# A change to a kernel

A Trainium2 kernel in raw Bass. Each change is traced through the code before it is run; then its result is given, and at the end why.

## The inputs

From the reference program:

~~~python
kernel_name = 'mk_decoder_preln_d1_seqx_r8_495d3c'
~~~

The reference program's inputs, by name, type and shape:

~~~text
x: float32 [4, 256, 256]
ctx_512: float32 [4, 256, 64]
L0_attn_Wqkv: float32 [768, 256]
L0_attn_Wout: float32 [256, 256]
L0_xattn_Wq: float32 [64, 64]
L0_xattn_Wk: float32 [64, 64]
L0_xattn_gamma_raw: float32 []
L0_ffn_gate_w: float32 [256, 64]
L0_ffn_bias: float32 [64]
L0_ffn_w_gate: float32 [64, 256, 96]
L0_ffn_w_up: float32 [64, 256, 96]
L0_ffn_w_down: float32 [64, 96, 256]
L0_ffn_ws_gate: float32 [256, 96]
L0_ffn_ws_up: float32 [256, 96]
L0_ffn_ws_down: float32 [96, 256]
~~~

## The kernel

This version passes the check below. Parts that the changes do not touch are left out, as marked.

~~~python
from contextlib import ExitStack
import numpy as np
import concourse.bass as bass
from concourse import mybir
F32 = mybir.dt.float32
BF16 = mybir.dt.bfloat16
I32 = mybir.dt.int32
ALU = mybir.AluOpType
ACT = mybir.ActivationFunctionType
AX = mybir.AxisListType.X
P = 128
B, S, E = 4, 256, 256
T = B * S
NT = T // P
TPB = S // P
H, D = 16, 16
DC = 64
HC = 4
TOPA = max(1, int(S * 0.3))
NE, KE, FF = 64, 6, 96
NG, KG = 8, 4
CAP = 2 * (2 * 128 * KE // NE)
CP = 64
SCALE = 2.5
NP = NE // 2
EPG = 8
PPG = EPG // 2
NSM = NE // EPG
GROUPS = ((0, 2), (2, 4), (4, 6), (6, 8))
NG2 = len(GROUPS)
RA = 8
RP = 22
ROW = 3 * E // 2
SLOTS = NE * CAP
FAR = 16384
NX = 4
BUNDLES = [(0,), (1,)] + [(p, p + 1) for p in range(2, NP - 2, 2)] + [(NP - 2,), (NP - 1,)]
NB = len(BUNDLES)
HOME = [n for n, pairs in enumerate(BUNDLES) for _ in pairs]
NY = 8
NZ = 8
PIECES = [(t, slice(0, E)) for t in range(NT - 1)] + [(NT - 1, slice(0, E // 2)), (NT - 1, slice(E // 2, E))]
NQ = 4
NS = NP - NQ
WARM_IN, WARM = 10, 30
EPS = 1e-5
NEG = -1e30
TERMS_Q = (0, 0, 0, 1, 1, 2)
TERMS_K = (0, 1, 2, 0, 1, 0)
KT = len(TERMS_Q) * D
HPC = P // D
STEPS = [(step[:-1] if step[0] not in "FGZ" else step[0], int(step[-1] if step[0] not in "FGZ" else step[1:])) for step in """
    A1a0 X00 A1a1 X10 A1b0 A1c0 A2a0 A1d0 A1b1 A2b0 A2c0 A2d0 A1c1 X20 A2a1 A2b1 F2 A1a2 A2c1 F28 MT0 A2d1 U00 U10 A1d1
    F3 U20 A1b2 F1 A1c2 F11 U30 U40 A1a3 A1d2 U50 A2a2 MS0 MT1 F13 A2b2 U01 A2c2 A1b3 A2d2 F12 U11 A1c3 A2a3 U21 F5 U31
    ME0 F3 U41 A2b3 F2 A2c3 U51 MS1 A2d3 F6 ME1 F3 A1d3 MT2 F8 D1b0 R0 D1a0 U02 D1c0 F3 U12 D1d0 F4 U22 D1e0 F6 D1a1 U32
    D20 F2 U42 F3 U52 ME2 MS2 MT3 F8 U03 F6 D1b1 D1c1 G9 D3a0 D3b0 U13 V0 G18 U23 F4 D1d1 D1e1 U33 D1a2 G1 F3 U43 P0 D21
    G3 U53 G6 MS3 G44 ME3 D1b2 F1 G47 MT4 F18 G8 D3a1 G17 F9 G25 F7 G16 F32 D1c2 F8 G2 F36 G9 F24 G7 F38 G13 F34 G2 F12
    Z2 F6 G3 F58 G3 F16 G17 F7 G38 F9 G7 F9 G22 F8 G1 F17 G2 F25 G7 F8 G7 D3b1 F13 G20 F26 U04 G25 U14 G15 F6 G97 F25 G2
    F34 G2 F13 G11 F23 G7 Z5 G1 F15 G8 U24 G9 F4 G3 F40 Z5 F70 G6 R1 F4 G1 F21 G9 F24 G7 D1d2 F39 G3 F49 D1e2 F48 G3 F21
    U34 F18 G2 F77 U44 G3 F87 G4 F27 G2 D22 G6 F1 G24 F17 P1 F20 G1 F44 G14 F26 G2 F16 G4 Z1 F31 G5 F6 G5 F3 G2 F17 G4
    F55 U54 G5 F3 G6 F31 G13 F6 G1 F80 G3 F35 G8 F17 G2 F1 G26 F64 G4 F63 G14 F7 G5 F62 D3a2 G18 F41 ME4 G14 F4 G9 F4
    G17 F5 G12 F21 G62 F4 G8 F18 D1a3 G4 F13 G4 D1b3 F36 G6 F8 G6 F6 G5 F27 Z7 F5 G8 F19 G8 D3b2 F37 G8 F47 G11 F10 G7
    F23 G15 F2 G5 F36 D1c3 F48 G1 F108 G3 F60 G4 F38 G5 F1 G6 F7 G5 F16 G9 F27 G107 F29 R2 F5 G13 D1d3 Z1 F22 D1e3 F36
    G4 F27 G9 F7 Z2 F21 D23 G5 F1 Z1 F19 G10 F5 Z4 G4 F10 Z5 F50 G7 F10 G2 Z5 F10 G7 F6 G16 F6 G22 Z4 F25 Z2 F4 Z4 G4 F3
    Z10 F1 Z9 G3 F20 Z10 F11 G2 Z7 G3 F1 G2 F25 G9 Z4 G13 F26 Z1 G4 F47 G2 Z35 F23 Z3 F3 G3 F41 Z7 G11 F5 G7 F1 Z7 F6 Z1
    G2 F24 P2 F7 G10 Z6 F8 G5 F11 Z9 F3 G8 F3 Z4 F38 Z4 G13 F5 G17 F8 Z27 G13 F6 G1 Z9 G2 F3 Z2 F14 Z10 G1 F10 Z15 F4
    Z10 F9 MS4 Z7 G13 F1 G8 F1 Z11 F7 Z8 F15 G2 F18 G3 F4 G2 F19 G11 F4 Z16 F20 Z8 G5 F12 G4 F5 Z9 G5 Z16 F2 Z25 F22 Z3
    F31 Z16 D3a3 Z3 F10 Z10 G21 F19 Z23 F1 Z2 F30 Z8 G5 Z7 G5 F9 Z9 F130 Z1 G11 D3b3 F6 Z5 G4 F17 Z5 F16 G3 F23 Z6 F5 G7
    F45 G19 F11 G4 F3 Z10 F3 G4 Z32 F16 G6 F5 G15 Z14 F9 G4 F3 Z9 F45 Z2 F47 Z17 G13 Z6 F1 Z8 F17 Z6 G6 Z7 F20 G113 Z16
    F20 Z1 F5 Z19 F37 Z9 G13 F23 Z3 G2 F2 R3 G13 F14 G6 Z3 F12 G8 Z20
""".split()]
S_UNITS = [("S", 0, 0), ("S", 0, 1), ("S", 1, 0), ("S", 1, 1), ("S", 1, 2), ("S", 1, 3)]
T_UNITS = [("T", 1, 0), ("T", 0, 0), ("T", 0, 1), ("T", 1, 1), ("T", 0, 2), ("T", 0, 3)]
AREAS = {"gen": [], "proj": [], "unit": [], "out": []}
USES = {"A1b": ("gen", "xnT"), "A1d": ("gen", "v"), "D1a": ("gen", "aT"), "D1d": ("gen", "onT"), "D1e": ("gen", "att"),
        "D3a": ("gen", "x3T"), "D3b": ("gen", "lg"), "X0": ("proj", "QT"), "X1": ("proj", "KT"), "A1c": ("proj", "qk"), "D1b": ("proj", "otok"),
        "P": ("gen", "pos")}
NORMS = []
for _st, _b in STEPS:
    if _st in USES:
        AREAS[USES[_st][0]].append((USES[_st][1], _b))
    NORMS += {"A1a": [("ln1", _b)], "D1e": [("ln2", _b)], "D2": [("ln3", _b)]}.get(_st, [])
    if _st == "X2":
        AREAS["unit"] += [("sim", 0), ("sim", 1)]
    if _st == "MT" and _b >= 1:
        AREAS["gen"] += [("mT", _b - 1)]
        AREAS["out"] += [(0, _b - 1), (1, _b - 1)]
    if _st[0] == "U":
        _n = int(_st[1])
        AREAS["unit"] += [(T_UNITS[_n], _b - 1)] * (_b >= 1) + [(S_UNITS[_n], _b)] * (_b < B)
AREAS["unit"] += [("sg", 0), ("sg", 1), ("sd", 0)]
AREAS["gen"] += [("pos", NG2 - 1)]
AREAS["proj"] += [("sd", 1)]
def nth(area, name):
    return AREAS[area].index(name)
def decoder_kernel(nc, x, cosT, sinT, ctxT, wxT, wqkvT, woT, gamma, gate_w, bias, w_gu, w_dn, ws_gu, ws_dn, out):
    slot_dram = nc.dram_tensor("slot_rows", [SLOTS, ROW], F32, kind="Internal").ap()
    z_dram = nc.dram_tensor("expert_rows", [T * 8, E], F32, kind="Internal").ap()
    with ExitStack() as ctx:
        def sb(name, shape, dt=F32):
            return ctx.enter_context(nc.sbuf_tensor(name, shape, dt))
        def pb(name, shape):
            return ctx.enter_context(nc.psum_tensor(name, shape, F32))
        def sem(name):
            return ctx.enter_context(nc.semaphore(name))
        res = sb("res", [P, NT, E])
        rows = sb("rows", [P, NT, ROW])
        x3 = rows[:, :, 0:E]
        meta = rows[:, :, E:ROW].rearrange("p t (e v) -> p t e v", v=2)
        x3T = sb("x3T", [P, 2, T])
        adj = sb("adj", [P, NT, S])
        ring = sb("ring", [P, RA, 2, 2, 2, FF])
        ring_dn = sb("ring_dn", [P, RA, 2, E])
        identf = sb("identf", [P, P])
        identb = sb("identb", [P, P], BF16)
        tri = sb("tri", [P, P], BF16)
        ones = sb("ones", [P, P], BF16)
        gatew = sb("gatew", [P, 2, NE])
        wsgu = sb("wsgu", [P, 2, 2 * FF])
        wsdn = sb("wsdn", [FF, E])
        biasb = sb("biasb", [P, NE])
        slot_token = sb("slot_token", [P, NQ])
        row_tile = sb("row_tile", [P, NQ], I32)
        count = adj[:, 0:T // S, :].rearrange("p t s -> p (t s)")
        ebase = sb("ebase", [P, NE])
        tok8 = sb("tok8", [P, NT])
        keep = sb("keep", [P, 4, NE])
        mv = sb("mv", [P, 3, TPB, 2])
        st6 = sb("st6", [P, TPB, 6])
        rstd = sb("rstd", [P, 3, TPB])
        srs = sb("srs", [P, TPB])
        gam = sb("gam", [P, 4])
        blank = sb("blank", [P, ROW])
        zero = blank[:, 0:E]
        cexp = sb("cexp", [P, 2])
        shift = sb("shift", [P, 3, TPB])
        grow = sb("grow", [P, TPB])
        nmean = sb("nmean", [P, TPB])
        ARENA = 31744
        arena = sb("arena", [P, ARENA])
        at = {"attention": 0, "moe": 0}
        def cut(phase, *shape, dt=F32):
            n = int(np.prod(shape))
            words = n if dt != BF16 else (n + 1) // 2
            a = arena[:, at[phase]:at[phase] + words]
            at[phase] += words
            if dt != F32:
                a = a.bitcast(dt)
            names = "abcde"[:len(shape)]
            if len(shape) > 1:
                a = a.rearrange(f"p ({' '.join(names)}) -> p {' '.join(names)}",
                                **{k: v for k, v in zip(names[1:], shape[1:])})
            return a
        AT = "attention"
        wqkv = cut(AT, 2, 3 * E)
        cosb = cut(AT, S)
        sinb = cut(AT, S)
        xn = cut(AT, 2, TPB, E)
        xnT = cut(AT, 2, 2, S)
        qkc = cut(AT, 4, S)
        qks = cut(AT, 4, S)
        parts = [cut(AT, 3, 4, S, dt=BF16),
                 ring_dn[:, RA - 6:].rearrange("p r e n -> p (r e n)")[:, 0:6 * S].bitcast(BF16).rearrange("p (j a s) -> p j a s", j=3, a=4)]
        qst1, kst1 = cut(AT, H, S, dt=BF16), cut(AT, H, S, dt=BF16)
        simS = cut(AT, NT, S)
        work = cut(AT, 2, S)
        wo = cut(AT, 2, E)
        masks, masksT = cut(AT, P, dt=BF16), cut(AT, P, dt=BF16)
        sel = cut(AT, H, P, dt=BF16)
        late = ring[:, RA - 6:].rearrange("p r e c g f -> p (r e c g f)")[:, 0:H * S].bitcast(BF16).rearrange("p (a h s) -> p a h s", a=2, h=H)
        qst = [cut(AT, H, S, dt=BF16), qst1, late[:, 0]]
        kst = [cut(AT, H, S, dt=BF16), kst1, late[:, 1]]
        vaug = cut(AT, 3, TPB, H, 32)
        nmax = cut(AT, TPB, H)
        nmr = cut(AT, TPB, H)
        nmp = cut(AT, TPB, P, dt=BF16)
        nmT = cut(AT, S, dt=BF16)
        prob = cut(AT, 6, 1024)
        oT = cut(AT, 4, S)
        otok = cut(AT, TPB, E)
        onT = cut(AT, 2, S)
        rec = cut(AT, TPB, H)
        mix = otok
        best = cut(AT, 2, 8)
        ctxs = prob[:, 0, :]
        wx = prob[:, 1, 0:2 * P].rearrange("p (a b) -> p a b", a=2)
        cq = prob[:, 2, :]
        ck = prob[:, 3, :]
# ... lines 189 to 202 stand in the diff
        eout = cut(MO, NT, NE + 2)
        selb = cut(MO, 2 * NT - 1, NE, dt=BF16)
        wsel = cut(MO, NT, NE)
        wsum = cut(MO, NT)
        kept = cut(MO, NT, NE)
        goal = cut(MO, NT, NE)
        rank = cut(MO, NT, NE)
        top8 = cut(MO, NT, 8)
        place = cut(MO, NT, 8, dt=I32)
        assert at[MO] <= 7680
        xg = arena[:, 0:NX * PPG * ROW].rearrange("p (x q w) -> p x q w", x=NX, q=PPG)
        at[MO] = NX * PPG * ROW + PPG * (ROW + 4)
        base = at[MO]
        hot = arena[:, 0:NQ * T].rearrange("p (q t) -> p q t", q=NQ)
        ring2 = cut(MO, RP - RA, 2 * 2 * 2 * FF + 2 * E)
        hsh = cut(MO, T)
        yrow = cut(MO, NY, E)
        ssh = yrow[:, 0:T // E].rearrange("p a b -> p (a b)")
        rowi = cut(MO, NP, dt=I32)
        wslot = cut(MO, NP)
        xgT = cut(MO, 2, 2, 2, P)
        act = cut(MO, 2, 2, FF)
        hid = cut(MO, 2, 2, FF)
        hidT = cut(MO, 2, 2, P)
        assert at[MO] <= ARENA
        at[MO] = base + (NP - RP - RA) * (8 * FF + 2 * E)
        zin = cut(MO, NZ, KE, E)
        fin = cut(MO, NZ, E)
        unit = pb("unit", [P, 2, 1024])
        proj = pb("proj", [P, 1024])
        gen = pb("gen", [P, 512])
        outp = pb("outp", [P, 512])
        tail_area = [unit[:, 0, 0:512], unit[:, 0, 512:1024], unit[:, 1, 0:512], unit[:, 1, 512:1024],
                     proj[:, 0:512], proj[:, 512:1024], gen, outp]
        genb = gen[:, :].bitcast(BF16)
        x_in = [sem(f"x_in{b}") for b in range(B)]
        ctx_in, gamma_in, rope_in, wqkv_in, wo_in, moe_in = (sem(n) for n in ("ctx_in", "gamma_in", "rope_in", "wqkv_in", "wo_in", "moe_in"))
        stack_in = [sem(f"stack_in{b}") for b in range(B)]
        blank_out = sem("blank_out")
        placed = [sem(f"placed{k}") for k in range(KE)]
        z_zeroed = sem("z_zeroed")
        ring_in = [sem(f"ring_in{i}") for i in range(RP)]
        slots_in = [sem(f"slots_in{i}") for i in range(NX)]
        scattered = [sem(f"scattered{i}") for i in range(NY)]
        z_in = [sem(f"z_in{i}") for i in range(NZ)]
        out_done = [sem(f"out_done{i}") for i in range(NZ)]
        dve_step, act_step, pool_step = sem("dve_step"), sem("act_step"), sem("pool_step")
        full = {a: sem(f"{a}_full") for a in AREAS}
        free = {"gen": sem("gen_free"), "proj": sem("proj_free"), "out": sem("out_free"),
                "unit": [sem("unit_free0"), sem("unit_free1")]}
        ident_ready, pads_ready, const_ready, order_ready, pick_ready, moe_pads = (
            sem(n) for n in ("ident_ready", "pads_ready", "const_ready", "order_ready", "pick_ready", "moe_pads"))
        zero_ready, ones_ready = sem("zero_ready"), sem("ones_ready")
        gamma_sig, gamma_ready, vaug_ready = sem("gamma_sig"), sem("gamma_ready"), sem("vaug_ready")
        var_ready, norm_ready, spread_ready = sem("var_ready"), sem("norm_ready"), sem("spread_ready")
        xn_ready, shuffled, sin_done, roped, part0, rest_ready, part1, part2 = (
            sem(n) for n in ("xn_ready", "shuffled", "sin_done", "roped", "part0", "rest_ready", "part1", "part2"))
        shift_ready, sim_ready, adj_row = (sem(n) for n in ("shift_ready", "sim_ready", "adj_row"))
        x3_ready = sem("x3_ready")
        sel_ready, place_ready = sem("sel_ready"), sem("place_ready")
        sh_act = sem("sh_act")
        index_ready = sem("index_ready")
        xt_full, xt_free, gu_full, act_ready, hid_ready, ht_full, ht_free, y_full, y_free = (
            sem(n) for n in ("xt_full", "xt_free", "gu_full", "act_ready", "hid_ready", "ht_full", "ht_free",
                             "y_full", "y_free"))
        fin_ready, count_ready, hot_ready, last_full = (
            sem(n) for n in ("fin_ready", "count_ready", "hot_ready", "last_full"))
        def filled(eng, area, name):
            eng.wait_ge(full[area], nth(area, name) + 1)
        def emptied(eng, area, name):
            n = nth(area, name)
            if area == "unit":
                eng.wait_ge(free["unit"][n % 2], n // 2 + 1)
            else:
                eng.wait_ge(free[area], n + 1)
        def unit_free(name):
            return free["unit"][nth("unit", name) % 2]
        def unit_at(name):
            return unit[:, nth("unit", name) % 2, :]
        def gate_up_weights(p):
# ... lines 283 to 296 left out
        def _(sp):
# ... lines 298 to 311 left out
            sp.dma_start(biasb[:, :], bias.to_broadcast((P, NE))).then_inc(moe_in, 16)
# ... lines 313 to 324 left out
            for stage, b in STEPS:
                if stage == "A2d":
# ... lines 327 to 330 left out
                    if b == B - 1:
                        sp.wait_ge(zero_ready, 1)
                        sp.dma_start(slot_dram.rearrange("(a p) w -> p a w", p=P), blank[:, :].unsqueeze(1).broadcast_to((P, SLOTS // P, ROW))).then_inc(blank_out, 16)
                        zv = z_dram.rearrange("(t p k) n -> t p k n", p=P, k=8)
                        for t in range(NT):
                            sp.dma_start(zv[t, :, 0:KE, :], zero[:, :].unsqueeze(1).broadcast_to((P, KE, E))).then_inc(z_zeroed, 16)
# ... lines 337 to 367 left out
        def _(pe):
# ... lines 369 to 414 left out
            def s_unit(b, key):
                _, t, u = key
# ... lines 417 to 424 left out
            def t_unit(b, key):
                _, kt, u = key
# ... lines 427 to 512 left out
            def router(b):
# ... lines 514 to 516 left out
                for t in range(TPB):
                    for c in range(2):
                        g = TPB * b + t
                        last = mm(gen[:, t * NE:(t + 1) * NE], x3T[:, c, g * P:(g + 1) * P], gatew[:, c, :], start=(c == 0), stop=(c == 1))
# ... lines 521 to 536 left out
            def positions(n):
# ... lines 538 to 542 left out
                t0, t1 = GROUPS[n]
                for j in range(t1):
                    last = mm(gen[:, t0 * NE:t1 * NE], ones[:, :] if j else tri[:, :], sf[:, (NT - 1 - j + t0) * NE:(NT - 1 - j + t1) * NE], start=(j == 0), stop=(j == t1 - 1))
                last.then_inc(full["gen"], 1)
            def keep_clock(n, area=proj):
                for _ in range(n):
                    mm(area[:, 0:384], ones[:, :], ones[:, :].unsqueeze(1).broadcast_to((P, 3, P)), start=True, stop=True)
# ... lines 550 to 574 left out
            def hidden(n):
# ... lines 576 to 578 left out
                for j, _ in enumerate(BUNDLES[n]):
# ... lines 580 to 631 left out
        def _(sc):
# ... lines 633 to 720 left out
            def scores(b):
# ... lines 722 to 724 left out
                act_fn(score[:, TPB * b:TPB * b + TPB, :], gen[:, 0:TPB * NE].rearrange("p (t e) -> p t e", t=TPB), ACT.Sigmoid).then_inc(free["gen"], 1)
# ... lines 726 to 765 left out
        def _(gp):
# ... lines 767 to 777 left out
            def inverse_root(kind, b):
# ... lines 779 to 783 left out
                pool.tensor_scalar(nmean[:, :], mv[:, k, :, 0], -1.0, None, ALU.mult)
                link(pool.tensor_scalar(srs[:, :], mv[:, k, :, 1], EPS, None, ALU.add))
                link(pool.tensor_tensor(rstd[:, k, :], srs[:, :], cexp[:, 0:1].broadcast_to((P, TPB)), ALU.pow))
                if kind == "ln2":
                    link(pool.tensor_scalar(rstd[:, k, :], rstd[:, k, :], gam[:, 2:3], None, ALU.mult))
                    link(pool.tensor_scalar(grow[:, :], rstd[:, k, :], 1.0, None, ALU.add))
                pool.tensor_tensor(shift[:, k, :], nmean[:, :], rstd[:, k, :], ALU.mult).then_inc(norm_ready, 1)
                gp.wait_ge(norm_ready, n + 1)
            def constants():
# ... lines 793 to 797 left out
                link(pool.affine_select(out=masks, in_=masks, compare_op=ALU.is_ge, fill=NEG, base=0,
                                        pattern=[[-1, P]], channel_multiplier=1))
                link(pool.memset(masksT, 0.0))
                link(pool.affine_select(out=masksT, in_=masksT, compare_op=ALU.is_ge, fill=NEG, base=0,
# ... lines 802 to 810 left out
            def gamma_constants():
                gp.wait_ge(gamma_sig, 1)
                link(pool.tensor_scalar(gam[:, 2:3], gam[:, 1:2], -1.0, 1.0, ALU.mult, ALU.add))
                pool.tensor_scalar(gam[:, 3:4], gam[:, 1:2], 0.5, None, ALU.mult).then_inc(gamma_ready, 1)
# ... lines 815 to 826 left out
            def times_sin(b):
# ... lines 828 to 830 left out
                pool.tensor_tensor(qks, qks, sinb.unsqueeze(1).broadcast_to((P, 4, S)), ALU.mult).then_inc(sin_done, 1)
            def rope_sum(b):
                if b >= 1:
                    gp.wait_ge(sin_done, b + 1)
                    emptied(gp, "proj", ("qk", b))
                    pool.tensor_tensor(qkc, qkc, qks, ALU.add).then_inc(roped, 1)
# ... lines 837 to 848 left out
            def routing_constants(_):
# ... lines 850 to 852 left out
                link(pool.memset(gsum, NEG))
                link(pool.memset(gpick, NEG))
                link(pool.memset(epick, 3 * NEG))
                link(pool.memset(cand[:, :, NE:], 3 * NEG))
# ... lines 857 to 860 left out
            def place_rows(n):
                if n and len(placements) == NT * KE:
                    gp.wait_ge(blank_out, 16)
                for _ in range(min(n, len(placements))):
                    done = NT * KE - len(placements)
                    t, k = placements.pop(0)
                    if done < TPB * KE and done % 2 == 0 and 0 <= done // 2 - 1 < len(T_UNITS) - 1:
                        filled(gp, "unit", (T_UNITS[done // 2 - 1], B - 1))
                    gp.wait_ge(place_ready, [t0 <= t < t1 for t0, t1 in GROUPS].index(True) + 1)
                    pool.indirect_dma_start(out=slot_dram, out_offset=bass.IndirectOffsetOnAxis(ap=place[:, t, k:k + 1], axis=0),
# ... lines 871 to 886 left out
            def scatter(p):
                gp.wait_ge(y_free, p + 1)
                pool.indirect_dma_start(out=z_dram, out_offset=bass.IndirectOffsetOnAxis(ap=rowi[:, p:p + 1], axis=0),
# ... lines 890 to 897 left out
        def _(ve):
            steps = [0]
            v = nc.vector
            def mark(ins):
                steps[0] += 1
                ins.then_inc(dve_step, 1)
                return steps[0]
            def need(n):
                ve.wait_ge(dve_step, n)
            def link(ins):
                need(mark(ins))
            def adjacency():
                rounds = (TOPA - 1) // 8
                col = (TOPA - 1) % 8
                for t in range(0, NT, 2):
                    ve.wait_ge(sim_ready, t // 4 + 1)
                    last = [0, 0]
                    for r in range(rounds + 1):
                        for i in range(2):
                            if last[i]:
                                need(last[i])
                            last[i] = mark(v.max(best[:, i, :], simS[:, t + i, :] if r == 0 else work[:, i, :]))
                            yield t
                        for i in range(2):
                            if r < rounds:
                                need(last[i])
                                last[i] = mark(v.match_replace(work[:, i, :], best[:, i, :], simS[:, t + i, :] if r == 0 else work[:, i, :], NEG))
                                yield t
                    emptied(ve, "unit", ("sim", t // 4))
                    for i in range(2):
                        need(last[i])
                        ins = v.scalar_tensor_tensor(adj[:, t + i, :], simS[:, t + i, :], best[:, i, col:col + 1], adj[:, t + i, :], ALU.is_ge, ALU.mult)
                        if i == 0:
                            end = mark(ins)
                    ins.then_inc(adj_row, 1)
                    need(end)
                    ve.wait_ge(adj_row, t // TPB + 1)
                    yield t + 2
                while True:
                    yield NT
            filler = adjacency()
            at_tile = [0]
            def fill(n):
                for _ in range(n):
                    at_tile[0] = max(at_tile[0], next(filler))
            def stats(kind, b, src):
# ... lines 944 to 946 left out
                ends = [mark(v.bn_stats(st6[:, t, :], src[:, t, :])) for t in range(TPB)]
# ... lines 948 to 951 left out
                for t in range(TPB):
                    need(ends[t])
# ... lines 954 to 967 left out
            def rope_products(b):
# ... lines 969 to 974 left out
                if b == 0:
                    done = mark(ins)
                else:
                    ins.then_inc(shuffled, 1)
                v.tensor_tensor(qkc, pv, cosb.unsqueeze(1).broadcast_to((P, 4, S)), ALU.mult).then_inc(free["proj"], 1)
                if b == 0:
                    need(done)
                    v.tensor_tensor(qks, qks, sinb.unsqueeze(1).broadcast_to((P, 4, S)), ALU.mult).then_inc(sin_done, 1)
            def rope_sum(b):
                if b >= 1:
                    return
                ve.wait_ge(sin_done, b + 1)
                emptied(ve, "proj", ("qk", b))
                v.tensor_tensor(qkc, qkc, qks, ALU.add).then_inc(roped, 1)
            def first_rest(b):
                if b == 0:
                    ve.wait_ge(part0, 1)
                    v.tensor_tensor(qkc, qkc, parts[0][:, 0], ALU.subtract).then_inc(rest_ready, 1)
            def third_part(b):
                if b == 0:
                    ve.wait_ge(part1, 1)
                    v.tensor_tensor(parts[0][:, 2], qkc, parts[0][:, 1], ALU.subtract).then_inc(part2, 1)
            def shifts_turned(b):
                if b >= 1:
                    filled(ve, "gen", ("mT", b - 1))
                    if b >= 2:
                        filled(ve, "unit", (T_UNITS[-1], b - 2))
                    v.tensor_copy(nmT, genb[:, 0:S]).then_inc(free["gen"], 1)
            def maxima(i):
                def step(b):
                    if b == B:
                        return
                    key = S_UNITS[i]
                    _, t, u = key
                    n = P * (t + 1)
                    c = 1024 // n
                    filled(ve, "unit", (key, b))
                    v.tensor_reduce(nmax[:, t, c * u:c * u + c], unit_at((key, b)).rearrange("p (h k) -> p h k", k=n), axis=AX,
                                    op=ALU.max, negate=True).then_inc(unit_free((key, b)), 1)
                return step
            def shift_parts(b):
                if b == B:
                    return
                emptied(ve, "unit", (S_UNITS[-1], b))
                emptied(ve, "unit", (S_UNITS[-2], b))
                if b >= 1:
                    filled(ve, "gen", ("mT", b - 1))
                link(v.tensor_copy(nmp[:, :, 0:H], nmax))
                link(v.tensor_tensor(nmr, nmax, nmp[:, :, 0:H], ALU.subtract))
                link(v.tensor_copy(nmp[:, :, H:2 * H], nmr))
                v.tensor_tensor(nmp[:, :, 2 * H:3 * H], nmr, nmp[:, :, H:2 * H], ALU.subtract).then_inc(shift_ready, 1)
            def add_transposed(b):
                filled(ve, "gen", ("aT", b))
                v.tensor_tensor(adj_of(b), adj_of(b), gen[:, :].rearrange("p (t e) -> p t e", t=TPB), ALU.add).then_inc(free["gen"], 1)
            def head_average(b):
                filled(ve, "proj", ("otok", b))
                ov = proj[:, :].rearrange("p (t h d) -> p t h d", t=TPB, d=32)
                link(v.reciprocal(rec, ov[:, :, :, D]))
                if b >= 1:
                    filled(ve, "gen", ("onT", b - 1))
                v.tensor_tensor(otok.rearrange("p t (h d) -> p t h d", d=D), ov[:, :, :, 0:D],
                                rec.unsqueeze(3).broadcast_to((P, TPB, H, D)), ALU.mult).then_inc(free["proj"], 1)
            def attention_residual(b):
                filled(ve, "gen", ("att", b))
                v.tensor_tensor(rows_of(b), rows_of(b), gen[:, :].rearrange("p (t e) -> p t e", t=TPB), ALU.add).then_inc(free["gen"], 1)
                emptied(ve, "gen", ("att", b))
                stats("ln2", b, rows_of(b))
            def mixing(b):
                ve.wait_ge(norm_ready, NORMS.index(("ln2", b)) + 1)
                ve.wait_ge(spread_ready, b + 1)
                for t in range(TPB):
                    r = res[:, TPB * b + t, :]
                    end = mark(v.scalar_tensor_tensor(r, r, grow[:, t:t + 1], mix[:, t, :], ALU.mult, ALU.add))
                need(end)
                stats("ln3", b, rows_of(b))
            def routing(n):
                t0, t1 = GROUPS[n]
                nt = t1 - t0
                ts = slice(t0, t1)
                gs = slice(t0 * NG, t1 * NG)
                if n == 0:
                    ve.wait_ge(stack_in[B - 1], 16 * 2 * len(TERMS_Q))
                    filled(ve, "gen", ("v", B - 1))
                    ve.wait_ge(pick_ready, 1)
                emptied(ve, "gen", ("lg", (t1 - 1) // TPB))
                done = mark(v.tensor_tensor(sbias[:, ts], score[:, ts], biasb[:, :].unsqueeze(1).broadcast_to((P, nt, NE)), ALU.add))
# ... lines 1061 to 1087 stand in the diff
                    done = mark(v.max(gtop[:, t, :], gsum[:, t, 0:NG]))
                    yield
                need(done)
                done = mark(v.tensor_copy(gpick[:, ts, 0:KG], gtop[:, ts, 0:KG]))
                yield
                need(done)
                for t in range(t0, t1):
# ... lines 1095 to 1106 stand in the diff
                    done = mark(v.max(etop[:, t, :], cand[:, t, 0:NE]))
                    yield
                need(done)
                done = mark(v.tensor_copy(epick[:, ts, 0:KE], etop[:, ts, 0:KE]))
                yield
                need(done)
                for t in range(t0, t1):
                    done = mark(v.match_replace(eout[:, t, :], epick[:, t, :], cand[:, t, :], -NEG))
                    yield
                need(done)
                chosen = selb[:, NT - 1 + t0:NT - 1 + t1, :]
                v.tensor_scalar(chosen, eout[:, ts, 0:NE], -NEG / 10, None, ALU.is_ge).then_inc(sel_ready, 1)
                yield
                fl = lambda a: a.rearrange("p t e -> p (t e)")
                ve.wait_ge(sel_ready, n + 1)
                done = mark(v.tensor_tensor(wsel[:, ts], score[:, ts], chosen, ALU.mult))
                yield
                need(done)
                done = mark(v.reduce_sum(wsum[:, ts], wsel[:, ts], axis=AX))
                yield
                need(done)
                done = mark(v.reciprocal(wsum[:, ts], wsum[:, ts]))
                yield
                need(done)
                v.scalar_tensor_tensor(meta[:, ts, :, 0], wsel[:, ts], SCALE, wsum[:, ts].unsqueeze(2).broadcast_to((P, nt, NE)), ALU.mult, ALU.mult)
                yield
                filled(ve, "gen", ("pos", n))
                taken = gen[:, t0 * NE:t1 * NE].rearrange("p (t e) -> p t e", t=nt)
                held = mark(v.scalar_tensor_tensor(kept[:, ts], taken, float(CAP), chosen, ALU.is_lt, ALU.mult))
                yield
                aim = mark(v.scalar_tensor_tensor(goal[:, ts], taken, -float(PPG), ebase[:, :].unsqueeze(1).broadcast_to((P, nt, NE)), ALU.mult, ALU.add))
                yield
                need(aim)
                done = mark(v.tensor_tensor(goal[:, ts], goal[:, ts], kept[:, ts], ALU.mult))
                yield
                v.tensor_tensor_scan(fl(rank[:, ts]), fl(keep[:, 0:nt, :]), fl(kept[:, ts]), 0.0, ALU.mult, ALU.add).then_inc(free["gen"], 1)
                yield
                need(done)
                for t in range(t0, t1):
                    done = mark(v.max(top8[:, t, :], goal[:, t, :]))
                    yield
                emptied(ve, "gen", ("pos", n))
                v.tensor_tensor(meta[:, ts, :, 1], rank[:, ts], tok8[:, ts].unsqueeze(2).broadcast_to((P, nt, NE)), ALU.add)
                yield
                need(done)
                v.tensor_scalar(place[:, ts], top8[:, ts], -1.0, float(FAR), ALU.mult, ALU.add).then_inc(place_ready, 1)
                yield
            routers = [routing(n) for n in range(NG2)]
            router_at = [0]
            def route_next(n):
                router_at[0] = n
            def route_some(n):
                for _ in range(n):
                    next(routers[router_at[0]], None)
            def shared_hidden(n):
                ve.wait_ge(sh_act, n + 1)
                cols = slice(n * 512, (n + 1) * 512)
                v.tensor_tensor(hsh[0:FF, cols], ssh[0:FF, cols], unit_at(("sg", n))[0:FF, 512:1024], ALU.mult).then_inc(unit_free(("sg", n)), 1)
            def shared_add(n):
                area, of = (("unit", unit_at(("sd", 0))), ("proj", proj[:, :]))[n]
                filled(ve, area, ("sd", n))
                r = res[:, 4 * n:4 * n + 4, :].rearrange("p t e -> p (t e)")
                v.tensor_tensor(r, r, of, ALU.add).then_inc(free["proj"] if n else unit_free(("sd", 0)), 1)
            def slot_meta(g):
                ve.wait_ge(slots_in[g % NX], 32 * (g // NX + 1))
                if g == 0:
                    ve.wait_ge(moe_pads, 1)
                cols = slice(PPG * g, PPG * (g + 1))
                for e in range(2):
                    first = (g % NX) * PPG * ROW + E + 2 * (EPG * g + e)
                    some = arena[CP * e:CP * e + CAP, first:first + PPG * (ROW + 4)].rearrange("p (q w) -> p q w", q=PPG)
                    v.tensor_copy(wslot[CP * e:CP * e + CAP, cols], some[:, :, 0])
                    ins = v.tensor_copy(rowi[CP * e:CP * e + CAP, cols], some[:, :, 1])
                ins.then_inc(index_ready, 1)
            def last_tokens():
                g = NSM - 1
                ve.wait_ge(slots_in[g % NX], 32 * (g // NX + 1))
                ve.wait_ge(count_ready, 1)
                need(mark(v.memset(row_tile[:, :], FAR)))
                for e in range(2):
                    first = (g % NX) * PPG * ROW + E + 2 * (EPG * g + e)
                    some = arena[CP * e:CP * e + CAP, first:first + PPG * (ROW + 4)].rearrange("p (q w) -> p q w", q=PPG)
                    end = mark(v.tensor_copy(row_tile[CP * e:CP * e + CAP, :], some[:, :, 1]))
                need(end)
                need(mark(v.tensor_scalar(row_tile[:, :], row_tile[:, :], 3, None, ALU.arith_shift_right)))
                need(mark(v.tensor_copy(slot_token[:, :], row_tile[:, :])))
# ... lines 1193 to 1208 left out
            for _ in routers[NG2 - 1]:
# ... lines 1210 to 1214 left out
            for m in range(NB + 3):
# ... lines 1216 to 1224 left out
                if 0 <= m - 1 < NB:
# ... lines 1226 to 1231 left out
                    v.tensor_tensor(hid[:, n % 2, 0:k, :], act[:, n % 2, 0:k, :], gates[:, :, FF:2 * FF], ALU.mult).then_inc(hid_ready, 1)
# ... lines 1233 to 1247 left out
            for i, (t, cols) in enumerate(PIECES):
# ... lines 1249 to 1252 left out
                half = mark(v.tensor_tensor(z[:, 0:3, cols], z[:, 0:3, cols], z[:, 3:6, cols], ALU.add))
                need(half)
                pair = mark(v.tensor_tensor(z[:, 0, cols], z[:, 0, cols], z[:, 1, cols], ALU.add))
                ve.wait_ge(last_full, t + 1)
                rest = mark(v.tensor_tensor(z[:, 2, cols], z[:, 2, cols], tail_area[t][:, cols], ALU.add))
                need(rest)
                v.tensor_tensor(fin[:, i % NZ, cols], z[:, 0, cols], z[:, 2, cols], ALU.add).then_inc(fin_ready, 1)
def rope_tables():
    inv = 1.0 / np.float32(10000.0) ** (np.arange(0, D, 2, dtype=np.float32) / np.float32(D))
    ang = np.outer(np.arange(S, dtype=np.float32), inv.astype(np.float32)).astype(np.float32)
    ang = np.concatenate([ang, ang], axis=-1).T
    sign = np.where(np.arange(D) % 2 == 0, -1.0, 1.0).astype(np.float32)[:, None]
    cos, sin = np.cos(ang).astype(np.float32), (np.sin(ang) * sign).astype(np.float32)
    return np.repeat(cos, HPC, axis=0), np.repeat(sin, HPC, axis=0)
def kernel(x, ctx_512, L0_attn_Wqkv, L0_attn_Wout, L0_xattn_Wq, L0_xattn_Wk, L0_xattn_gamma_raw, L0_ffn_gate_w, L0_ffn_bias,
# ... lines 1268 to 1275 left out
    gu = _np.stack([a(L0_ffn_w_gate), a(L0_ffn_w_up)], axis=2).reshape(NP, 2, 2, P, 2, FF)
    ins = {
# ... lines 1278 to 1285 left out
        "bias": a(L0_ffn_bias).reshape(1, NE),
        "w_gu": gu.transpose(0, 3, 1, 2, 4, 5).reshape(NP, P, 8 * FF),
        "w_dn": a(L0_ffn_w_down).reshape(NP, 2, FF, E).transpose(0, 2, 1, 3).reshape(NP, FF, 2 * E),
        "ws_gu": _np.concatenate([a(L0_ffn_ws_gate), a(L0_ffn_ws_up)], axis=1),
# ... lines 1290 to 1301 left out
~~~

## The check

Each version is built for the chip and then run in the instruction-level simulator with its race detector on. The run must end, and the outputs must be finite and agree with the reference within bounds. A version can fail by a data race, a semaphore race, a deadlock, NaN or inf, wrong values, a read of memory that it has not written, or a refusal by the build. The simulator fills memory that was never written with NaN and refuses most reads of bytes that still belong to an earlier tile.

## Change 1, to the kernel above

~~~diff
--- before.py
+++ after.py
@@ -189,14 +189,12 @@
         MO = "moe"
         score = cut(MO, NT, NE)
         sbias = cut(MO, NT, NE)
-        hi1, lo1 = cut(MO, NT * NG, 4), cut(MO, NT * NG, 4)
-        hi2, lo2, ta2, tb2 = (cut(MO, NT * NG, 2) for _ in range(4))
-        hi3, lo3, ta3, tb3 = (cut(MO, NT * NG, 1) for _ in range(4))
+        hi, lo = cut(MO, NT * NG, 4), cut(MO, NT * NG, 4)
+        duo = cut(MO, NT * NG, 10)
         gsum = cut(MO, NT, 12)
         gtop = cut(MO, NT, 8)
         gpick = cut(MO, NT, 8)
         gout = cut(MO, NT, 12)
-        gpen = cut(MO, NT, NG)
         cand = cut(MO, NT, NE + 2)
         etop = cut(MO, NT, 8)
         epick = cut(MO, NT, 8)
@@ -1061,27 +1059,24 @@
                 yield
                 g8 = sbias[:, ts].rearrange("p t (g j) -> p (t g) j", j=NE // NG)
                 need(done)
-                hi = mark(v.tensor_tensor(hi1[:, gs], g8[:, :, 0:4], g8[:, :, 4:8], ALU.max))
-                yield
-                lo = mark(v.tensor_tensor(lo1[:, gs], g8[:, :, 0:4], g8[:, :, 4:8], ALU.min))
-                yield
-                for h, l, ho, lw, ta, tb, w in ((hi1, lo1, hi2, lo2, ta2, tb2, 2), (hi2, lo2, hi3, lo3, ta3, tb3, 1)):
-                    h, l, ho, lw, ta, tb = (a[:, gs] for a in (h, l, ho, lw, ta, tb))
-                    need(hi)
-                    hi_next = mark(v.tensor_tensor(ho, h[:, :, 0:w], h[:, :, w:2 * w], ALU.max))
-                    yield
-                    v.tensor_tensor(ta, h[:, :, 0:w], h[:, :, w:2 * w], ALU.min)
-                    yield
-                    need(lo)
-                    both = mark(v.tensor_tensor(tb, l[:, :, 0:w], l[:, :, w:2 * w], ALU.max))
-                    yield
-                    need(both)
-                    lo = mark(v.tensor_tensor(lw, ta, tb, ALU.max))
-                    hi = hi_next
-                    yield
-                tg = lambda a: a[:, gs].rearrange("p (t g) o -> p t (g o)", t=nt)
-                need(lo)
-                done = mark(v.tensor_tensor(gsum[:, ts, 0:NG], tg(hi3), tg(lo3), ALU.add))
+                high, low, sums = hi[:, gs], lo[:, gs], duo[:, gs]
+                top = mark(v.tensor_tensor(high, g8[:, :, 0:4], g8[:, :, 4:8], ALU.max))
+                yield
+                low_done = mark(v.tensor_tensor(low, g8[:, :, 0:4], g8[:, :, 4:8], ALU.min))
+                yield
+                need(top)
+                cross = sums[:, :, 4:8].rearrange("p g (i j) -> p g i j", j=2)
+                v.tensor_tensor(cross, high[:, :, 0:2].unsqueeze(3).broadcast_to((P, nt * NG, 2, 2)),
+                                high[:, :, 2:4].unsqueeze(2).broadcast_to((P, nt * NG, 2, 2)), ALU.add)
+                yield
+                near = high.rearrange("p g (i j) -> p g i j", j=2)
+                v.tensor_tensor(sums[:, :, 8:10], near[:, :, :, 0], near[:, :, :, 1], ALU.add)
+                yield
+                need(low_done)
+                done = mark(v.tensor_tensor(sums[:, :, 0:4], high, low, ALU.add))
+                yield
+                need(done)
+                done = mark(v.tensor_reduce(gsum[:, ts, 0:NG], sums.rearrange("p (t g) c -> p t g c", t=nt), axis=AX, op=ALU.max))
                 yield
                 need(done)
                 for t in range(t0, t1):
@@ -1095,12 +1090,10 @@
                     done = mark(v.match_replace(gout[:, t, :], gpick[:, t, :], gsum[:, t, :], -NEG))
                     yield
                 need(done)
-                done = mark(v.tensor_scalar(gpen[:, ts], gout[:, ts, 0:NG], -NEG / 10, NEG, ALU.is_lt, ALU.mult))
-                yield
-                need(done)
-                done = mark(v.tensor_tensor(cand[:, ts, 0:NE].rearrange("p t (g j) -> p t g j", g=NG),
-                                            sbias[:, ts].rearrange("p t (g j) -> p t g j", g=NG),
-                                            gpen[:, ts].unsqueeze(3).broadcast_to((P, nt, NG, NE // NG)), ALU.add))
+                for t in range(t0, t1):
+                    done = mark(v.scalar_tensor_tensor(cand[:, t, 0:NE].rearrange("p (g j) -> p g j", g=NG),
+                                                       gout[:, t, 0:NG].unsqueeze(2).broadcast_to((P, NG, NE // NG)), NEG / 2,
+                                                       sbias[:, t].rearrange("p (g j) -> p g j", g=NG), ALU.add, ALU.min))
                 yield
                 need(done)
                 for t in range(t0, t1):
~~~

### Trace

1. The diff, hunk by hunk.
 - Hunk 1 drops hi1..tb3 and gpen. It adds hi and lo, each [P, 64, 4], and duo [P, 64, 10], in the MO part of arena.
 - Hunk 2 replaces the pairwise top-two tree in `routing(n)` with sums into `duo` and a `tensor_reduce` max into gsum. Its marks go to dve_step, and the number of `yield`s changes.
 - Hunk 3 replaces gpen and the add into cand with a per-tile `scalar_tensor_tensor` on gout and sbias, with one `yield` after the loop.

2. Space. The old words were 256·2 + 128·4 + 64·4 + 64 (gpen) = 1344. The new words are 512 + 640 = 1152. The area shrinks, so `at[MO] <= 7680` holds.

3. Does `duo` hold every pair that can be the top two? high[i] = max(g[i], g[i+4]), and low[i] is the min.
 - Columns 0:4 are high[i]+low[i].
 - Columns 4:8 are high[0],high[1] against high[2],high[3].
 - Columns 8:10 are high0+high1 and high2+high3.
 That is 4 + 4 + 2 = 10 sums, all columns written. A top-two pair is either one (high, low) pair or two highs, and all six pairs of highs are there. The max is the same value as before.

4. Ordering inside hunk 2. `need(top)` precedes every read of high, and `need(low_done)` precedes the read of low. The cross and near writes carry no mark, but the later `sums[:, :, 0:4]` write is marked and `need(done)` follows it before the reduce. The Trainium skill calls VectorE's queue strict FIFO. The three writes touch different columns, and the marked one is the last of them, so its count stands behind both others. The operands are fp32 in SBUF on VectorE, and the broadcast shapes [P, nt*8, 2, 2] match. This closes.

5. Values in hunk 3. A picked group has gout = 1e30, and 1e30 - 5e29 = 5e29, so the min gives sbias. An unpicked group has a small gsum, so the result is about -5e29, below any real score. Four groups of eight leave 32 real candidates for the top 8. The pads at 3·NEG in cand and epick still match only each other. eout marks the same six. `done` is the last tile's mark, and dve_step counts cover the earlier ones. The values close.

6. What else rides on these blocks? The `yield`s are spent by `route_some(n)`, which calls `next(routers[...])` n times. The step table holds fixed G numbers, and `fill` takes F in the same style. STEPS is not in the diff. Does moving faster through `routing` reach a wait too early? The waits inside include `emptied(... "lg")`, `sel_ready` and `filled(ve, "gen", ("pos", n))`.

7. Count for n = 0, nt = 2, before the change: sbias 1; high and low 3; two tree levels of four yields 11; gsum 12; gtop 14; gpick 15; gout 17; gpen 18; cand 19; etop 21; epick 22; eout 24; chosen 25; wsel 26; wsum 27; reciprocal 28; meta 29. The 30th `next` meets `filled(ve, "gen", ("pos", 0))`.

8. The same count after the change: sbias 1; high, low, cross, near, sums and reduce bring it to 7; gtop 9; gpick 10; gout 12; cand 13; etop 15; epick 16; eout 18; chosen 19; wsel 20; wsum 21; reciprocal 22; meta 23. The 24th `next` meets the wait, six earlier.

9. The table after R0 reads, from its first G on, `G9 D3a0 D3b0 U13 V0 G18 U23 F4 D1d1 D1e1 U33 D1a2 G1 F3 U43 P0 D21 G3 U53`. The G total before P0 is 9 + 18 + 1 = 28. The old code arrives at P0 with 28 steps spent and meets the wait in the following `G3`, after P0 in the table. The new code meets it in `G18`, which covers steps 10 to 27, and so before U23, D1e1, U33, D1a2 and U43 on VectorE.

10. Can PE reach `positions(0)` without those VectorE stages? The full count is `nth("gen", ("pos", 0)) + 1`. AREAS is built in STEPS order, so onT 1 (D1d1), att 1 (D1e1) and aT 2 (D1a2) must all be filled before pos 0. gen is one [P, 512] PSUM buffer. att 1 is released by `attention_residual(1)` and aT 2 by `add_transposed(2)`, both on VectorE and both behind the blocked wait. aT 2 cannot be written over att 1 until that release.

11. A second chain gives the same result. In `unit`, each U step for b = 3 adds a T then an S entry, so every S lands on one parity. U23's S unit is freed by `maxima(2)` on VectorE, and U33's S unit needs that half. VectorE is held before U23, so PE cannot get past U33 to P0.

12. Could the wait be met some other way? full["gen"] is raised only as PE fills gen areas in order. The earlier fills give at most the index of the last one PE reached, below pos 0. The dispatch loops (lines 1193 to 1208 and PE's) are left out. The printed names `route_some`, `route_next` and `fill`, and the old margin of 28 steps against 30, fit the table being run in order on each engine.

13. Group 1 as a check of that reading. After R1 the G numbers are 1, 9, 7, 3, 3, 2, 3, 4, 2, with D22 next. The old 30th step falls in `G4` after U44, and the new 24th falls in `G2` before U44. U44 has b = B, so `maxima` returns at once and nothing is owed to PE. The passing code's early wait there is harmless, which agrees with the model. Group 0 is the one with real work behind the wait.

14. Weighing. The arithmetic, space and same-engine ordering close. Forecast: VectorE waits for pos 0 while PE waits for gen and for the unit half that only VectorE releases. This cycle follows from program order on every schedule. What keeps it from certainty is the unseen dispatch loop.

Verdict before the run: it deadlocks (chance of passing: 7 in 100).

### Result

The version deadlocked.

~~~text
DeadlockException: Deadlock detected!
simulate(): machine quiescent with 35 timeline(s) still parked — deadlock:
  core 0 I-1096: parked on SemWait { wait: SyncWait { sync_type: semaphore, id: 183, ant_name: Some("unit_free1"), wait_mode: sem_ge_imm, wait_value: Some(19), wait_reg: None }, receive_overhead_ns: 29 }
  core 0 I-143: parked on SemWait { wait: SyncWait { sync_type: semaphore, id: 177, ant_name: Some("unit_full"), wait_mode: sem_ge_imm, wait_value: Some(43), wait_reg: None }, receive_overhead_ns: 0 }
  core 0 I-2149: parked on SemWait { wait: SyncWait { sync_type: semaphore, id: 177, ant_name: Some("unit_full"), wait_mode: sem_ge_imm, wait_value: Some(41), wait_reg: None }, receive_overhead_ns: 8 }
[cut]
~~~

## Trying a fix

Steps 9 and 11 found this fault. `unit_free1` at 19 is the release of unit entry 37, U23's S unit, wanted before entry 39, U33's S. `unit_full` at 41 and 43 names later U43 and U53 T fills. The message is cut.

~~~diff
--- before.py
+++ after.py
@@ -1078,4 +1078,6 @@
                 need(done)
                 done = mark(v.tensor_reduce(gsum[:, ts, 0:NG], sums.rearrange("p (t g) c -> p t g c", t=nt), axis=AX, op=ALU.max))
+                for _ in range(5):
+                    yield
                 yield
                 need(done)
@@ -1095,5 +1097,5 @@
                                                        gout[:, t, 0:NG].unsqueeze(2).broadcast_to((P, NG, NE // NG)), NEG / 2,
                                                        sbias[:, t].rearrange("p (g j) -> p g j", g=NG), ALU.add, ALU.min))
-                yield
+                    yield
                 need(done)
                 for t in range(t0, t1):
~~~

Five empty yields put gsum's last yield back at 12, and a yield per cand tile restores 18 and 19. The wait for pos returns to the 30th call in all four groups, behind P0 for group 0, and every later step keeps its old place in the table. No instruction, semaphore increment or space total changes. The remaining risk is a fault in the new sums or the min that the deadlock hid; the trace's arithmetic makes that small. Chance of passing: 92 in 100.

The patched version passed the check.

The run confirms that the padded generator clears the deadlock; it was not run on a chip. The patch cures the fault: the wait sits at the 30th call again. It keeps both rewrites but gives up the fewer steps, since five `next` calls per group issue nothing. Smaller G numbers before P0 in STEPS are another place to mend. That filling entry 39 waits on entry 37 was a reading of left-out PE lines.

## Why change 1 failed

The G numbers in STEPS are a budget counted in `yield`s of `routing(n)`. The entries before P0 spend 28 of them, and VectorE may stand at the wait for pos 0 only after its own work that PE needs before P0 is issued. Before the change that wait lay in the 30th call, beyond the 28, and that margin protected these lines.

The deciding rule comes from the code: each engine runs its stream in order and the waits form a cycle. A chip would hang too, since the Trainium skill lists unsatisfiable semaphore waits as a cause of hangs (not run).

The trace in hindsight. Steps 7 to 9 decided it, and they hold: the counts of both bodies and the 28 spent before P0. Step 11 named the very release in the message. The gen chain of step 10 is a further obstacle that the printed message lines do not show. They do not show VectorE's own wait for pos 0 either; that it stood there follows from the counts, and the patch, which moves only `yield`s, bears it out. Step 12 rested on the left-out dispatch loops; the deadlock and the pass of the patched version, which restores the old counts, support its reading. The sums in `duo` of steps 3 and 4 and the cand rewrite of step 5 both stand in the patched version, and its outputs agreed with the reference.

To carry over. When an edit changes how many `yield`s a generator has, and a fixed table advances it by counts, recount which table entry now meets each semaphore wait. Then check that the producer of that wait needs nothing from the entries behind it.
